# A change to a kernel

A Trainium2 kernel in Tile for eight cores. Each change is traced through the code before it is run; then its result is given, and at the end why.

## The reference

~~~python
import numpy as np
import jax
import jax.numpy as jnp
def _softmax(x, axis=-1):
    return jax.nn.softmax(x, axis=axis)
def _gelu(x):
    return jax.nn.gelu(x, approximate=True)
def _silu(x):
    return jax.nn.silu(x)
def _sigmoid(x):
    return jax.nn.sigmoid(x)
def _layernorm(x, axis=-1, eps=1e-05):
    m = jnp.mean(x, axis=axis, keepdims=True)
    v = jnp.var(x, axis=axis, keepdims=True)
    return (x - m) / jnp.sqrt(v + eps)
def _scatter_add(tgt, idx, src, axis=0):
    return tgt.at[idx].add(src)
def _segment_sum(src, seg, n):
    return jax.ops.segment_sum(src, seg, n)
kernel_name = 'mk_seq_postln_d1_jaxref_r8_bf8921'
def setup_float32(seed: int=0):
    np.random.seed(seed)
    _w = jnp.asarray
    def _L0_attn_setup():
        import jax, jax.numpy as jnp
        import numpy as np
        DIM = 128
        HEADS = 16
        DIM_HEAD = 64
        key = jax.random.key(0)
        ks = jax.random.split(key, 6)
        inner = HEADS * DIM_HEAD
        s = lambda fan_in: 1.0 / np.sqrt(fan_in)
        return {'x': jax.random.normal(ks[0], (4, 512, DIM), dtype=jnp.float32), 'W_qkv': jax.random.normal(ks[1], (DIM, inner * 3), dtype=jnp.float32) * s(DIM), 'W_f': jax.random.normal(ks[2], (DIM_HEAD, DIM_HEAD), dtype=jnp.float32) * s(DIM_HEAD), 'b_f': jax.random.normal(ks[3], (DIM_HEAD,), dtype=jnp.float32) * 0.01, 'W_out': jax.random.normal(ks[4], (inner, DIM), dtype=jnp.float32) * s(inner), 'b_out': jax.random.normal(ks[5], (DIM,), dtype=jnp.float32) * 0.01}
    _L0_attn_in = _L0_attn_setup()
    def _L0_ffn_setup():
        import jax, jax.numpy as jnp
        import numpy as np
        NUM_EXPERTS = 8
        TOP_K = 2
        key = jax.random.key(0)
        ks = jax.random.split(key, 6)
        B, S, D, F = (2, 256, 128, 512)
        E = NUM_EXPERTS
        sd = 1.0 / np.sqrt(D)
        sf = 1.0 / np.sqrt(F)
        return {'x': jax.random.normal(ks[0], (B, S, D), dtype=jnp.float32), 'gate_w': jax.random.normal(ks[1], (E, D), dtype=jnp.float32) * sd, 'w1': jax.random.uniform(ks[2], (F, E, D), dtype=jnp.float32, minval=-sd, maxval=sd), 'b1': jax.random.uniform(ks[3], (E, F), dtype=jnp.float32, minval=-sd, maxval=sd), 'w2': jax.random.uniform(ks[4], (D, E, F), dtype=jnp.float32, minval=-sf, maxval=sf), 'b2': jax.random.uniform(ks[5], (E, D), dtype=jnp.float32, minval=-sf, maxval=sf)}
    _L0_ffn_in = _L0_ffn_setup()
    _d = {'L0_attn_x': _L0_attn_in['x'], 'L0_attn_W_qkv': _L0_attn_in['W_qkv'], 'L0_attn_W_f': _L0_attn_in['W_f'], 'L0_attn_b_f': _L0_attn_in['b_f'], 'L0_attn_W_out': _L0_attn_in['W_out'], 'L0_attn_b_out': _L0_attn_in['b_out'], 'L0_ffn_gate_w': _L0_ffn_in['gate_w'], 'L0_ffn_w1': _L0_ffn_in['w1'], 'L0_ffn_b1': _L0_ffn_in['b1'], 'L0_ffn_w2': _L0_ffn_in['w2'], 'L0_ffn_b2': _L0_ffn_in['b2']}
    _x0 = _d['L0_attn_x']
    _d['L0_attn_x'] = jax.random.normal(jax.random.fold_in(jax.random.key(0), 1), (8, 512, 128), dtype=_x0.dtype)
    del _x0
    return _d
def reference_float32(L0_attn_x, L0_attn_W_qkv, L0_attn_W_f, L0_attn_b_f, L0_attn_W_out, L0_attn_b_out, L0_ffn_gate_w, L0_ffn_w1, L0_ffn_b1, L0_ffn_w2, L0_ffn_b2):
    def _L0_attn_ref(x, W_qkv, W_f, b_f, W_out, b_out):
        import jax, jax.numpy as jnp
        import numpy as np
        DIM = 128
        HEADS = 16
        DIM_HEAD = 64
        B, N, C = x.shape
        H, D = (HEADS, DIM_HEAD)
        qkv = x @ W_qkv
        q, k, v = jnp.split(qkv, 3, axis=-1)
        reshape = lambda t: t.reshape(B, N, H, D).transpose(0, 2, 1, 3)
        q, k, v = (reshape(q), reshape(k), reshape(v))
        fmap = lambda t: jax.nn.relu(t @ W_f + b_f)
        q = fmap(q)
        k = fmap(k)
        kv = jnp.einsum('bhnd,bhne->bhde', k, v)
        out = jnp.einsum('bhnd,bhde->bhne', q, kv)
        k_sum = k.sum(axis=2)
        normalizer = jnp.einsum('bhnd,bhd->bhn', q, k_sum)
        out = out / (normalizer[..., None] + 1e-06)
        out = out.transpose(0, 2, 1, 3).reshape(B, N, H * D)
        return out @ W_out + b_out
    def _L0_ffn_ref(x, gate_w, w1, b1, w2, b2):
        import jax, jax.numpy as jnp
        import numpy as np
        NUM_EXPERTS = 8
        TOP_K = 2
        logits = jnp.einsum('bsd,ed->bse', x, gate_w)
        probs = jax.nn.softmax(logits, axis=-1)
        topk_probs, topk_idx = jax.lax.top_k(probs, TOP_K)
        oh = jax.nn.one_hot(topk_idx, NUM_EXPERTS, dtype=x.dtype)
        h = jnp.einsum('bsd,fed,bske->bskf', x, w1, oh)
        h = h + jnp.take(b1, topk_idx, axis=0)
        h = jax.nn.gelu(h)
        y = jnp.einsum('bskf,def,bske->bskd', h, w2, oh)
        y = y + jnp.take(b2, topk_idx, axis=0)
        out = jnp.sum(y * topk_probs[..., None], axis=-2)
        return out
    x = L0_attn_x
    x = _layernorm(x + _L0_attn_ref(x, L0_attn_W_qkv, L0_attn_W_f, L0_attn_b_f, L0_attn_W_out, L0_attn_b_out), axis=-1)
    x = _layernorm(x + _L0_ffn_ref(x, L0_ffn_gate_w, L0_ffn_w1, L0_ffn_b1, L0_ffn_w2, L0_ffn_b2), axis=-1)
    return x
_drawn_inputs = setup_float32
def setup_float32(seed=0):
    import zlib
    import numpy as np
    out = dict(_drawn_inputs(seed))
    spreads = {}
    factors = {'L0_attn_b_f': 8.0, 'L0_attn_b_out': 4.464, 'L0_ffn_b1': 7.025, 'L0_ffn_b2': 4.959}
    for name, (base, spread) in spreads.items():
        noise = np.random.default_rng([zlib.crc32(name.encode()), seed]).standard_normal(out[name].shape)
        drawn = base * np.exp(spread * noise) if base else spread * noise
        out[name] = jnp.asarray(drawn.astype(out[name].dtype))
    for name, factor in factors.items():
        out[name] = (out[name] * factor).astype(out[name].dtype)
    return out
def setup_inputs():
    return {k: jnp.asarray(v).astype(jnp.bfloat16) for k, v in setup_float32(0).items()}
def reference(**inputs):
    out = reference_float32(**{k: v.astype(jnp.float32) for k, v in inputs.items()})
    return jax.tree.map(lambda v: v.astype(jnp.bfloat16), out)
~~~

## The kernel

This version passes the check below.

~~~python
import concourse.bass as bass
from concourse import mybir
from concourse.masks import make_identity
from collections import deque
from contextlib import ExitStack
F32 = mybir.dt.float32
BF = mybir.dt.bfloat16
A = mybir.ActivationFunctionType
ALU = mybir.AluOpType
AX = mybir.AxisListType
def input_shard_spec():
    return {"L0_attn_x": (("core_a", "core_b", "hbm"), None, None)}
def kernel(tc, ins, outs):
    nc = tc.nc
    x = ins["L0_attn_x"]
    wqkv = ins["L0_attn_W_qkv"]
    wf = ins["L0_attn_W_f"]
    bfv = ins["L0_attn_b_f"]
    wo = ins["L0_attn_W_out"]
    bo = ins["L0_attn_b_out"]
    gw = ins["L0_ffn_gate_w"]
    w1 = ins["L0_ffn_w1"]
    b1 = ins["L0_ffn_b1"]
    w2 = ins["L0_ffn_w2"]
    b2 = ins["L0_ffn_b2"]
    out = outs[0]
    ET = mybir.EngineType
    with ExitStack() as st:
        cp = st.enter_context(tc.sbuf_pool(name="const", bufs=1))
        wk = st.enter_context(tc.sbuf_pool(name="work", bufs=3))
        sm = st.enter_context(tc.sbuf_pool(name="small", bufs=2))
        pp = st.enter_context(tc.psum_pool(name="pp", bufs=1))
        bankA = [pp.tile([128, 1024], F32, name=f"ba{i}") for i in range(2)]
        bankB = [pp.tile([128, 512], F32, name=f"bb{i}") for i in range(4)]
        ring = {"a": 0, "b": 0}
        def C(shape, dt, name):
            return cp.tile(shape, dt, name=name)
        def PA():
            ring["a"] += 1
            return bankA[(ring["a"] - 1) % 2]
        def PB():
            ring["b"] += 1
            return bankB[(ring["b"] - 1) % 4]
        def T16(p, n):
            return p[:].bitcast(BF)[:, 0:n * 128].rearrange("p (t c) -> p t c", t=n)
        xtm = C([128, 4, 128], BF, "xtm")
        xT = C([128, 4, 128], BF, "xT")
        xTn = C([128, 4, 128], BF, "xTn")
        wqkT = C([128, 16, 128], BF, "wqkT")
        wf2 = C([128, 64], BF, "wf2")
        w1n = C([128, 4, 8, 128], BF, "w1n")
        w1s = C([128, 8, 4, 128], BF, "w1s")
        wv = C([128, 1024], BF, "wv")
        wos = C([128, 8, 128], BF, "wos")
        w2T = C([128, 32, 128], BF, "w2T")
        w1T = C([128, 4096], BF, "w1T")
        brep = C([128, 128], BF, "brep")
        nb = C([128, 64], BF, "nb")
        bx = C([128, 2], F32, "bx")
        b512 = C([128, 1], F32, "b512")
        borep = C([128, 128], BF, "borep")
        b2p = C([128, 128], BF, "b2p")
        bgp = C([128, 128], BF, "bgp")
        bgs = C([128, 128], BF, "bgs")
        gwT = C([128, 8], BF, "gwT")
        cst = C([128, 128], BF, "cst")
        ones = C([128, 1], BF, "ones")
        ident = C([128, 128], BF, "ident")
        warm = C([128, 8], F32, "warm")
        wrm = C([128, 128], BF, "wrm")
        sel = C([128, 2], F32, "sel")
        mh = C([128, 4], F32, "mh")
        rec = C([128, 64], BF, "rec")
        kvT = C([128, 8, 128], BF, "kvT")
        x1m = C([128, 4, 129], BF, "x1m")
        gatep = C([128, 4, 128], BF, "gatep")
        wqf = C([128, 2048], BF, "wqf")
        kp = C([128, 4, 1024], BF, "kp")
        qp = C([128, 8, 512], BF, "qp")
        qs = C([128, 8, 512], BF, "qs")
        Kd = C([128, 8, 2], BF, "Kd")
        gt = C([128, 1024], BF, "gt")
        rn = C([128, 64], F32, "rn")
        M = C([128, 8, 128], BF, "M")
        x1T = C([128, 4, 128], BF, "x1T")
        acc = C([128, 4, 128], F32, "acc")
        accb = C([128, 4, 128], F32, "accb")
        gate = C([128, 4, 8], F32, "gate")
        of = C([128, 4, 128], BF, "of")
        every = [C([64, 8, 2, 128], BF, f"every{h}") for h in range(4)]
        ms = st.enter_context(ExitStack())
        ms.enter_context(tc.manual_schedule(engines={ET.PE, ET.Activation, ET.DVE, ET.Pool, ET.SP}))
        nc.sync.dma_start(out=wqkT[:, 8:16, :], in_=wqkv[:, 1024:2048], transpose=True)
        nc.scalar.dma_start(out=wf2[:], in_=wf[:, :].unsqueeze(0).broadcast_to([2, 64, 64]))
        nc.scalar.dma_start(out=xtm[:], in_=x[0].rearrange("(p t) c -> p t c", t=4))
        nc.vector.memset(warm[:], 0.0)
        nc.scalar.activation(warm[:], warm[:], A.Gelu_apprx_tanh)
        nc.vector.memset(wrm[:], 0.0)
        nc.vector.memset(cst[:], 1.0 / 128)
        nc.vector.memset(ones[:], 1.0)
        nc.vector.memset(bgp[:], 0.0)
        nc.vector.memset(bgs[:], 0.0)
        nc.vector.memset(b2p[:], 0.0)
        nc.gpsimd.dma_start(out=brep[:], in_=bfv[:].unsqueeze(0).unsqueeze(0).broadcast_to([128, 2, 64]))
        make_identity(nc, ident[:])
        nc.gpsimd.dma_start(out=bgp[0:32, :], in_=b1[:, :].rearrange("e (t f) -> (e t) f", f=128))
        nc.gpsimd.dma_start(out=bgp[32:40, :], in_=gw[:, :])
        nc.gpsimd.dma_start(out=borep[:], in_=bo[:].unsqueeze(0).broadcast_to([128, 128]))
        nc.gpsimd.dma_start(out=b2p[0:8, :], in_=b2[:, :])
        nc.sync.dma_start(out=wqkT[:, 0:8, :], in_=wqkv[:, 0:1024], transpose=True)
        w1r = w1[:, :, :].rearrange("(t p) e d -> p t e d", p=128)
        for h in range(2):
            nc.sync.dma_start(out=w1n[:, :, 4 * h:4 * h + 4, :], in_=w1r[:, :, 4 * h:4 * h + 4, :])
        nc.sync.dma_start(out=wv[:], in_=wqkv[:, 2048:3072])
        nc.sync.dma_start(out=wos[:], in_=wo[:, :].rearrange("(j p) c -> p j c", p=128))
        nc.vector.memset(sel[:], 0.0)
        nc.vector.memset(sel[0:64, 0:1], 1.0)
        nc.vector.memset(sel[64:128, 1:2], 1.0)
        nc.vector.memset(mh[:], -0.5)
        nc.vector.memset(kvT[:], 0.0)
        nc.vector.memset(x1m[:], 1.0)
        nc.vector.memset(gatep[:], 0.0)
        pw = bankB[3]
        for i in range(27):
            nc.tensor.matmul(pw[:, 0:128], wrm[:], wrm[:], start=True, stop=True)
        wqf4 = wqf[:].rearrange("p (g j r d) -> p g r j d", g=2, r=2, d=64)
        def fold(g, dst):
            for b in range(8):
                for r in range(2):
                    rs = slice(64 * r, 64 * r + 64)
                    nc.tensor.matmul(dst[r][:, b * 64:(b + 1) * 64], wqkT[rs, g * 8 + b, :], wf2[rs, :], start=True, stop=True)
        pfk = [bankB[0], bankB[1]]
        fold(1, pfk)
        pbc = bankB[3]
        nc.tensor.matmul(pbc[:, 0:1], brep[:], cst[:, 0:1], start=True, stop=True)
        nc.vector.tensor_scalar(nb[:], brep[:, 0:64], -1.0, None, ALU.mult)
        pxt = T16(bankB[2], 4)
        for t in range(4):
            nc.tensor.transpose(pxt[:, t], xtm[:, t], ident[:])
        pfk4 = [p[:].rearrange("p (j d) -> p j d", j=8) for p in pfk]
        nc.scalar.activation(wqf4[:, 1, 0, 0:4], pfk4[0][:, 0:4], A.Copy)
        nc.scalar.activation(wqf4[:, 1, 0, 4:8], pfk4[0][:, 4:8], A.Copy)
        nc.vector.tensor_copy(wqf4[:, 1, 1, 0:4], pfk4[1][:, 0:4])
        for t in range(4):
            nc.tensor.matmul(pbc[:, 1:2], xtm[:, t], ones[:], start=(t == 0), stop=(t == 3))
        nc.vector.tensor_copy(bx[:], pbc[:, 0:2])
        bcol, xcol = bx[:, 0:1], bx[:, 1:2]
        nc.vector.tensor_copy(xT[:], pxt)
        nc.vector.tensor_copy(wqf4[:, 1, 1, 4:8], pfk4[1][:, 4:8])
        for m in range(2):
            nc.gpsimd.tensor_copy(
                xTn[:, 2 * m:2 * m + 2].rearrange("p o (r q) -> p o r q", r=2),
                xT[:, 2 * m:2 * m + 2].rearrange("p r (q o) -> p o r q", o=2))
        xT2 = xTn[:].rearrange("p t n -> p (t n)")
        nc.gpsimd.tensor_copy(bgs[0:32, :], bgp[0:32, :])
        nc.gpsimd.tensor_tensor(bgs[32:40, 1:128], bgp[32:40, 0:127], bgp[32:40, 127:128].broadcast_to([8, 127]), ALU.subtract)
        for i in range(4):
            nc.tensor.matmul(bankA[1][:, 0:128], wrm[:], wrm[:], start=True, stop=True)
        pfq = bankA[0]
        fold(0, [pfq[:, 0:512], pfq[:, 512:1024]])
        pfq4 = pfq[:].rearrange("p (r j d) -> p r j d", r=2, d=64)
        for hj in range(2):
            nc.scalar.activation(wqf4[:, 0, :, 4 * hj:4 * hj + 4], pfq4[:, :, 4 * hj:4 * hj + 4], A.Copy)
        nb8 = nb[:].unsqueeze(1).broadcast_to([128, 8, 64])
        def ksum(g, t):
            for j in range(4 * g, 4 * g + 4):
                nc.tensor.matmul(pks[:, 4 * j + t:4 * j + t + 1], kp[:, t, j * 128:(j + 1) * 128], ones[:], start=True, stop=True)
        def GT(g, *ts):
            for t in ts:
                nc.tensor.matmul(pG[g][:, 0:512], xtm[:, t], kp[:, t, g * 512:(g + 1) * 512], start=(t == 0), stop=(t == 3))
        def gt_ev(g):
            nc.vector.scalar_tensor_tensor(
                gt[:, g * 512:(g + 1) * 512].rearrange("p (h d) -> p h d", h=8), brep[:, 0:64].unsqueeze(1).broadcast_to([128, 8, 64]), xcol,
                pG[g][:].rearrange("p (h d) -> p h d", h=8), ALU.mult, ALU.add)
        def kq_k(i, b):
            g, t = divmod(i, 4)
            pk = bankB[b]
            nc.tensor.matmul(pk[:], xT[:, t], wqf[:, 1024 + g * 512:1024 + (g + 1) * 512], start=True, stop=True)
            nc.vector.tensor_tensor(
                kp[:, t, g * 512:(g + 1) * 512].rearrange("p (h d) -> p h d", h=8),
                pk[:].rearrange("p (h d) -> p h d", h=8), nb8, ALU.max)
        def kq_q(i):
            pq = bankA[(i + 1) % 2]
            for j in (2 * i, 2 * i + 1):
                nc.tensor.matmul(pq[:, 512 * (j % 2):512 * (j % 2) + 512], wqf[:, j * 128:(j + 1) * 128], xT2, start=True, stop=True)
            nc.scalar.activation(qp[:, 2 * i:2 * i + 2].rearrange("p j n -> p (j n)"), pq[:], A.Relu, bias=bcol)
        def dummy(n):
            for i in range(n):
                nc.tensor.matmul(bankA[1][:, 0:128], wrm[:], wrm[:], start=True, stop=True)
        pG = [bankB[3], bankB[1]]
        kq_k(0, 0)
        kq_k(1, 2)
        kq_k(2, 1)
        kq_q(0)
        kq_k(3, 0)
        kq_q(1)
        pbg = T16(bankB[3], 1)[:, 0]
        nc.tensor.transpose(pbg, bgs[:], ident[:])
        nc.vector.tensor_copy(w1s[:, :, :, 0:1].rearrange("p e t o -> p (e t o)"), pbg[:, 0:32])
        nc.vector.tensor_copy(gwT[:], pbg[:, 32:40])
        kq_k(4, 2)
        kq_k(5, 1)
        kq_q(2)
        GT(0, 0, 1)
        kq_k(6, 0)
        GT(0, 2)
        kq_k(7, 2)
        GT(0, 3)
        gt_ev(0)
        kq_q(3)
        pks = bankB[0][:, 0:32]
        for t in range(4):
            ksum(0, t)
        GT(1, 0, 1)
        for t in range(4):
            ksum(1, t)
        GT(1, 2, 3)
        w2f = w2[:, :, :].rearrange("d e f -> d (e f)")
        for q in range(4):
            e0_, e1_ = 2 * q, 2 * q + 2
            nc.gpsimd.tensor_tensor(
                w1s[:, e0_:e1_, :, 1:128].rearrange("p e t d -> p t e d"),
                w1n[:, :, e0_:e1_, 0:127],
                w1n[:, :, e0_:e1_, 127:128].broadcast_to([128, 4, 2, 127]),
                ALU.subtract,
            )
            nc.sync.dma_start(
                out=w1T[:, q * 1024:(q + 1) * 1024].rearrange("p (b f) -> p b f", f=128),
                in_=w1s[:, e0_:e1_].rearrange("p e t d -> p (e t d)"),
                transpose=True,
            )
            if q < 2:
                nc.sync.dma_start(out=w2T[:, q * 16:(q + 1) * 16, :], in_=w2f[:, q * 2048:(q + 1) * 2048], transpose=True)
        nc.vector.tensor_scalar(b512[:], bcol, 512.0, None, ALU.mult)
        ks1 = C([128, 8], F32, "ks1")
        nc.vector.reduce_sum(ks1[:], pks.rearrange("p (j t) -> p j t", t=4), axis=AX.X)
        nc.vector.scalar_tensor_tensor(
            Kd[:], ks1[:].unsqueeze(2).broadcast_to([128, 8, 2]), b512[:, 0:1],
            sel[:].unsqueeze(1).broadcast_to([128, 8, 2]), ALU.add, ALU.mult)
        ring["b"] = 2
        pkv = {}
        def kv_mm(g):
            pkv[g] = PB()
            for j in range(4):
                jj = 4 * g + j
                nc.tensor.matmul(pkv[g][:, j * 128:(j + 1) * 128], wv[:, jj * 128:(jj + 1) * 128], gt[:, jj * 128:(jj + 1) * 128], start=True, stop=True)
        def kv_ev(g):
            p3 = pkv[g][:].rearrange("p (j d) -> p j d", j=4)
            sl = slice(4 * g, 4 * g + 4)
            nc.scalar.activation(kvT[0:64, sl, 0:64], p3[0:64, :, 0:64], A.Copy)
            nc.scalar.activation(kvT[64:128, sl, 64:128], p3[64:128, :, 64:128], A.Copy)
        Mf = M[:].rearrange("p j c -> p (j c)")
        def M_mm(g):
            p = bankA[g]
            for j in range(4):
                jj = 4 * g + j
                nc.tensor.matmul(p[:, j * 128:(j + 1) * 128], kvT[:, jj], wos[:, jj], start=True, stop=True)
            nc.scalar.activation(Mf[:, g * 512:(g + 1) * 512], p[:, 0:512], A.Copy)
        def norm(ts):
            n0, n1 = 16 * ts[0], 16 * ts[-1] + 16
            pn = PB()
            for t in ts:
                for j in range(8):
                    c = 16 * t - n0 + 2 * j
                    nc.tensor.matmul(pn[:, c:c + 2], qp[:, j, t * 128:(t + 1) * 128], Kd[:, j], start=True, stop=True)
            def ev():
                nc.vector.tensor_scalar_add(rn[:, n0:n1], pn[:, 0:n1 - n0], 1e-6)
                with nc.allow_low_precision(reason="bf16 matmul operand"):
                    nc.vector.reciprocal(rec[:, n0:n1], rn[:, n0:n1])
            return ev
        pf = [None] * 4
        def bcast(t):
            p = T16(PB(), 8)
            for j in range(8):
                for r in range(2):
                    c = t * 16 + 2 * j + r
                    nc.tensor.transpose(p[64 * r:64 * r + 64, j], rec[:, c:c + 1].broadcast_to([128, 64]), ident[:])
            tok = slice(t * 128, (t + 1) * 128)
            return lambda: nc.vector.tensor_tensor(qs[:, :, tok], qp[:, :, t * 128:(t + 1) * 128], p, ALU.mult)
        def final(t):
            p = PA() if t < 2 else PB()
            o = p[:, 0:128]
            pf[t] = o
            nc.tensor.matmul(o, xT2[:, t * 128:(t + 1) * 128], ident[:], start=True, stop=False)
            nc.tensor.matmul(o, cst[:], borep[:], start=False, stop=False)
            for j in range(8):
                nc.tensor.matmul(o, qs[:, j, t * 128:(t + 1) * 128], M[:, j], start=False, stop=(j == 7))
        mvs = {}
        def bn(key, src):
            bst = sm.tile([128, 6], F32, name="bst")
            nc.vector.bn_stats(bst[:], src)
            mvs[key] = bst
        def agg(key):
            bst = mvs.pop(key)
            mv = sm.tile([128, 2], F32, name="mv")
            ve = sm.tile([128, 1], F32, name="ve")
            rstd = sm.tile([128, 1], F32, name="rstd")
            nc.vector.bn_aggr(mv[:], bst[:])
            nc.vector.tensor_scalar_add(ve[:], mv[:, 1:2], 1e-5)
            nc.gpsimd.tensor_tensor(rstd[:], ve[:], mh[:, 0:1], ALU.pow)
            mvs[key] = (mv, rstd)
        def stats(key, src):
            bn(key, src)
            agg(key)
        def apply1(t):
            mv, rstd = mvs.pop(("a", t))
            nc.vector.tensor_scalar(x1m[:, t, 1:129], pf[t], mv[:, 0:1], rstd[:, 0:1], ALU.subtract, ALU.mult)
        pts = {}
        def trP(t):
            pts[t] = pt = T16(PB(), 1)[:, 0]
            nc.tensor.transpose(pt, x1m[:, t, 0:128], ident[:])
        def trC(t):
            nc.vector.tensor_copy(x1T[:, t], pts.pop(t))
        def tr(t):
            trP(t)
            trC(t)
        kv_mm(0)
        kv_ev(0)
        n0 = norm([0])
        gt_ev(1)
        n0()
        norm([1, 2, 3])()
        kv_mm(1)
        kv_ev(1)
        m0 = bcast(0)
        M_mm(0)
        M_mm(1)
        m0()
        bcast(1)()
        m2 = bcast(2)
        ring["a"] = 0
        final(0)
        m2()
        bn(("a", 0), pf[0])
        m3 = bcast(3)
        final(1)
        agg(("a", 0))
        m3()
        final(2)
        bn(("a", 1), pf[1])
        apply1(0)
        agg(("a", 1))
        final(3)
        tr(0)
        bn(("a", 2), pf[2])
        rt = {}
        def logits(hf):
            rt[hf] = pl = PB()
            for tt in range(2):
                nc.tensor.matmul(pl[:, tt * 8:(tt + 1) * 8], x1T[:, 2 * hf + tt], gwT[:], start=True, stop=True)
        def router(hf):
            ts = slice(2 * hf, 2 * hf + 2)
            S = [128, 2, 8]
            mx, z, mk, th, den, dr, ex = (sm.tile(S, F32, name=n) for n in ("mx", "z", "mk", "th", "den", "dr", "ex"))
            sme = sm.tile([128, 2], F32, name="sme")
            smr = sm.tile([128, 2], F32, name="smr")
            pl3 = rt[hf][:, 0:16].rearrange("p (t e) -> p t e", t=2)
            def s0():
                for tt in range(2):
                    nc.vector.max(mx[:, tt], pl3[:, tt])
            def s1():
                nc.vector.tensor_tensor(z[:], pl3, mx[:, :, 0:1].broadcast_to(S), ALU.subtract)
                nc.vector.tensor_tensor(mk[:], pl3, mx[:, :, 1:2].broadcast_to(S), ALU.is_ge)
                nc.scalar.activation(th[:], z[:], A.Tanh, scale=0.5)
            def s2():
                nc.vector.tensor_scalar(den[:], th[:], -1.0, 1.0, ALU.mult, ALU.add)
            def s3():
                nc.vector.reciprocal(dr[:], den[:])
            def s4():
                nc.vector.scalar_tensor_tensor(ex[:], th[:], 1.0, dr[:], ALU.add, ALU.mult)
            def s5():
                nc.vector.reduce_sum(sme[:], ex[:], axis=AX.X)
            def s6():
                nc.vector.reciprocal(smr[:], sme[:])
            def s7():
                for tt in range(2):
                    nc.vector.scalar_tensor_tensor(gate[:, 2 * hf + tt], ex[:, tt], smr[:, tt:tt + 1], mk[:, tt], ALU.mult, ALU.mult)
                nc.gpsimd.tensor_copy(gatep[:, ts, 0:8], gate[:, ts])
            return [s0, s1, s2, s3, s4, s5, s6, s7]
        gTs = C([128, 4, 128], BF, "gTs")
        b2s = {}
        pgts = {}
        def b2T(hf):
            pgts[hf] = pgt = T16(PB(), 2)
            for tt in range(2):
                nc.tensor.transpose(pgt[:, tt], gatep[:, 2 * hf + tt], ident[:])
        def b2C(hf):
            nc.vector.tensor_copy(gTs[:, 2 * hf:2 * hf + 2], pgts.pop(hf))
        def b2M(t):
            b2s[t] = PB()
            nc.tensor.matmul(b2s[t][:, 0:128], gTs[:, t], b2p[:], start=True, stop=True)
            if t % 2:
                nc.scalar.activation(accb[:, t], b2s.pop(t)[:, 0:128], A.Copy)
        outv = out[:, :, :].rearrange("b (q o m r) c -> q b m o (r c)", o=2, m=2, r=2)
        hs_, hTs, ys = {}, {}, {}
        def H(s):
            t, ep = divmod(s, 4)
            p = PA()
            for r in range(2):
                for ft in range(4):
                    i = (2 * ep + r) * 4 + ft
                    nc.tensor.matmul(p[:, (r * 4 + ft) * 128:(r * 4 + ft + 1) * 128], w1T[:, i * 128:(i + 1) * 128], x1T[:, t], start=True, stop=True)
            hs_[s] = p
        def G(s):
            hT = wk.tile([128, 8, 128], BF, name="hT")
            nc.scalar.activation(hT[:].rearrange("p f n -> p (f n)"), hs_.pop(s)[:], A.Gelu_apprx_tanh)
            hTs[s] = hT
        def Y(s):
            t, ep = divmod(s, 4)
            hT = hTs.pop(s)
            y = PB()
            ys[s] = [y[:, 0:128], y[:, 128:256] if s < 15 else PB()[:, 0:128]]
            for r in range(2):
                for ft in range(4):
                    nc.tensor.matmul(ys[s][r], hT[:, r * 4 + ft, :], w2T[:, (2 * ep + r) * 4 + ft, :], start=(ft == 0), stop=(ft == 3))
        fill = deque()
        def filler():
            for _ in range(2 if len(fill) > 4 else 1):
                if fill:
                    fill.popleft()()
        def AC(s):
            t, ep = divmod(s, 4)
            y = ys.pop(s)
            for r in range(2):
                e = 2 * ep + r
                a_ = (acc, accb)[r][:, t]
                if e == 1 and t % 2 == 0:
                    nc.vector.tensor_scalar(a_, y[r], gate[:, t, e:e + 1], None, ALU.mult)
                else:
                    in1 = x1m[:, t, 1:129] if e == 0 else a_
                    nc.vector.scalar_tensor_tensor(a_, y[r], gate[:, t, e:e + 1], in1, ALU.mult, ALU.add)
                filler()
        def ln2_steps(t):
            key = ("b", t)
            st_ = {}
            def add():
                nc.vector.tensor_tensor(acc[:, t], acc[:, t], accb[:, t], ALU.add)
            def ag():
                bst = mvs[key]
                st_["mv"] = mv = sm.tile([128, 2], F32, name="mv")
                nc.vector.bn_aggr(mv[:], bst[:])
            def pw_():
                mv = st_["mv"]
                ve = sm.tile([128, 1], F32, name="ve")
                rstd = sm.tile([128, 1], F32, name="rstd")
                nc.vector.tensor_scalar_add(ve[:], mv[:, 1:2], 1e-5)
                nc.gpsimd.tensor_tensor(rstd[:], ve[:], mh[:, 0:1], ALU.pow)
                mvs[key] = (mv, rstd)
            def ap():
                LN2(t)
                send(t)
            skip = [lambda: None] * (2 if t < 3 else 0)
            return [add, lambda: bn(key, acc[:, t]), ag, pw_] + skip + [ap]
        def LN2(t):
            mv, rstd = mvs.pop(("b", t))
            nc.vector.tensor_scalar(of[:, t], acc[:, t], mv[:, 0:1], rstd[:, 0:1], ALU.subtract, ALU.mult)
        H(0)
        G(0)
        apply1(1)
        agg(("a", 2))
        trP(1)
        bn(("a", 3), pf[3])
        trC(1)
        agg(("a", 3))
        H(1)
        G(1)
        ring["b"] = 0
        logits(0)
        r0 = router(0)
        r0[0]()
        r0[1]()
        apply1(2)
        trP(2)
        r0[2]()
        r0[3]()
        trC(2)
        r0[4]()
        r0[5]()
        apply1(3)
        r0[6]()
        r0[7]()
        H(2)
        G(2)
        Y(0)
        AC(0)
        H(3)
        G(3)
        trP(3)
        fill.append(lambda: trC(3))
        Y(1)
        AC(1)
        H(4)
        G(4)
        Y(2)
        AC(2)
        b2T(0)
        fill.append(lambda: b2C(0))
        H(5)
        G(5)
        Y(3)
        AC(3)
        cc = st.enter_context(tc.collective(replica_groups=[list(range(8))], shared_outs=[ev[:] for ev in every], sems=4))
        def send(t):
            inc = 0
            for r in range(2):
                inc += cc.remote_dma_broadcast_einops(every[t][:, :, r], of[64 * r:64 * r + 64, t], remote_sem=cc.sems[t], repeat="R p f -> S p R f")
            cc.wait_inc(cc.sems[t], inc, acquire=[every[t][:]])
            nc.sync.dma_start(out=outv[:, :, t // 2, t % 2], in_=every[t][:].rearrange("q b r c -> q b (r c)"))
        def b2add(t):
            nc.vector.tensor_tensor(accb[:, t], accb[:, t], b2s.pop(t)[:, 0:128], ALU.add)
        for s in range(4, 16):
            if s + 2 < 16:
                H(s + 2)
                G(s + 2)
            if s == 4:
                b2M(1)
            if s == 5:
                b2M(0)
                fill.append(lambda: b2add(0))
                logits(1)
                fill.extend(router(1))
            if s == 8:
                b2T(1)
                fill.appendleft(lambda: b2C(1))
            Y(s)
            if s in (10, 11):
                b2M(s - 8)
            if s == 10:
                fill.append(lambda: b2add(2))
            if s == 15:
                fill.clear()
            AC(s)
            if s == 5:
                fill.extend(ln2_steps(0))
            if s in (7, 11):
                fill.extend(ln2_steps(s // 4))
        for f in ln2_steps(3):
            f()
~~~

## The check

Each version is built for the chip and then run in the instruction-level simulator with its race detector on. The run must end, and the outputs must be finite and agree with the reference within bounds. A version can fail by a data race, a semaphore race, a deadlock, NaN or inf, wrong values, a read of memory that it has not written, or a refusal by the build. The simulator fills memory that was never written with NaN and refuses most reads of bytes that still belong to an earlier tile. Tile gives a tile its slot at its first write; tiles of one tag take their slots in the order in which the code first writes them, while other ready work may be reordered; a deadlock over slots is found when the kernel is built.

## Change 1, to the kernel above

~~~diff
--- before.py
+++ after.py
@@ -322,8 +322,8 @@
         norm([1, 2, 3])()
         kv_mm(1)
         kv_ev(1)
+        M_mm(0)
         m0 = bcast(0)
-        M_mm(0)
         M_mm(1)
         m0()
         bcast(1)()
@@ -337,12 +337,14 @@
         agg(("a", 0))
         m3()
         final(2)
+        apply1(0)
+        trP(0)
         bn(("a", 1), pf[1])
-        apply1(0)
+        final(3)
+        trC(0)
         agg(("a", 1))
-        final(3)
-        tr(0)
         bn(("a", 2), pf[2])
+        agg(("a", 2))
         rt = {}
         def logits(hf):
             rt[hf] = pl = PB()
@@ -386,11 +388,11 @@
                 nc.tensor.transpose(pgt[:, tt], gatep[:, 2 * hf + tt], ident[:])
         def b2C(hf):
             nc.vector.tensor_copy(gTs[:, 2 * hf:2 * hf + 2], pgts.pop(hf))
-        def b2M(t):
-            b2s[t] = PB()
-            nc.tensor.matmul(b2s[t][:, 0:128], gTs[:, t], b2p[:], start=True, stop=True)
-            if t % 2:
-                nc.scalar.activation(accb[:, t], b2s.pop(t)[:, 0:128], A.Copy)
+        def b2M(*ts):
+            p = PB()
+            for i, t in enumerate(ts):
+                nc.tensor.matmul(p[:, 128 * i:128 * i + 128], gTs[:, t], b2p[:], start=True, stop=True)
+            nc.scalar.activation(accb[:, ts[0]:ts[-1] + 1].rearrange("p t c -> p (t c)"), p[:, 0:128 * len(ts)], A.Copy)
         outv = out[:, :, :].rearrange("b (q o m r) c -> q b m o (r c)", o=2, m=2, r=2)
         hs_, hTs, ys = {}, {}, {}
         def H(s):
@@ -418,23 +420,26 @@
             for _ in range(2 if len(fill) > 4 else 1):
                 if fill:
                     fill.popleft()()
+        first_b = {0: 6, 1: 1, 2: 3, 3: 1}
         def AC(s):
             t, ep = divmod(s, 4)
             y = ys.pop(s)
+            if s == 14:
+                merge(nc.vector, t)
             for r in range(2):
                 e = 2 * ep + r
-                a_ = (acc, accb)[r][:, t]
-                if e == 1 and t % 2 == 0:
-                    nc.vector.tensor_scalar(a_, y[r], gate[:, t, e:e + 1], None, ALU.mult)
-                else:
-                    in1 = x1m[:, t, 1:129] if e == 0 else a_
-                    nc.vector.scalar_tensor_tensor(a_, y[r], gate[:, t, e:e + 1], in1, ALU.mult, ALU.add)
+                in1 = a_ = acc[:, t]
+                if e == 0:
+                    in1 = x1m[:, t, 1:129]
+                elif e == first_b[t] or (e > first_b[t] and e % 2 and t > 0 and s < 14):
+                    in1 = a_ = accb[:, t]
+                nc.vector.scalar_tensor_tensor(a_, y[r], gate[:, t, e:e + 1], in1, ALU.mult, ALU.add)
                 filler()
+        def merge(eng, t):
+            eng.tensor_tensor(acc[:, t], acc[:, t], accb[:, t], ALU.add)
         def ln2_steps(t):
             key = ("b", t)
             st_ = {}
-            def add():
-                nc.vector.tensor_tensor(acc[:, t], acc[:, t], accb[:, t], ALU.add)
             def ag():
                 bst = mvs[key]
                 st_["mv"] = mv = sm.tile([128, 2], F32, name="mv")
@@ -449,55 +454,56 @@
             def ap():
                 LN2(t)
                 send(t)
-            skip = [lambda: None] * (2 if t < 3 else 0)
-            return [add, lambda: bn(key, acc[:, t]), ag, pw_] + skip + [ap]
+            if t < 3:
+                return [lambda: merge(nc.gpsimd, t), lambda: None, lambda: bn(key, acc[:, t]), ag, pw_, ap]
+            return [lambda: bn(key, acc[:, t]), ag, pw_, ap]
         def LN2(t):
             mv, rstd = mvs.pop(("b", t))
-            nc.vector.tensor_scalar(of[:, t], acc[:, t], mv[:, 0:1], rstd[:, 0:1], ALU.subtract, ALU.mult)
+            eng = nc.gpsimd if t < 3 else nc.vector
+            eng.tensor_scalar(of[:, t], acc[:, t], mv[:, 0:1], rstd[:, 0:1], ALU.subtract, ALU.mult)
         H(0)
         G(0)
         apply1(1)
-        agg(("a", 2))
         trP(1)
         bn(("a", 3), pf[3])
         trC(1)
         agg(("a", 3))
         H(1)
         G(1)
-        ring["b"] = 0
+        ring["b"] = 3
         logits(0)
         r0 = router(0)
-        r0[0]()
-        r0[1]()
+        for f in r0[0:3]:
+            f()
         apply1(2)
-        trP(2)
-        r0[2]()
         r0[3]()
-        trC(2)
         r0[4]()
-        r0[5]()
         apply1(3)
-        r0[6]()
-        r0[7]()
+        for f in r0[5:]:
+            f()
+        ring["b"] = 1
         H(2)
         G(2)
         Y(0)
         AC(0)
         H(3)
         G(3)
+        trP(2)
+        fill.append(lambda: trC(2))
+        Y(1)
+        AC(1)
         trP(3)
         fill.append(lambda: trC(3))
-        Y(1)
-        AC(1)
         H(4)
         G(4)
         Y(2)
         AC(2)
         b2T(0)
-        fill.append(lambda: b2C(0))
+        b2C(0)
         H(5)
         G(5)
         Y(3)
+        b2M(0, 1)
         AC(3)
         cc = st.enter_context(tc.collective(replica_groups=[list(range(8))], shared_outs=[ev[:] for ev in every], sems=4))
         def send(t):
@@ -506,29 +512,24 @@
                 inc += cc.remote_dma_broadcast_einops(every[t][:, :, r], of[64 * r:64 * r + 64, t], remote_sem=cc.sems[t], repeat="R p f -> S p R f")
             cc.wait_inc(cc.sems[t], inc, acquire=[every[t][:]])
             nc.sync.dma_start(out=outv[:, :, t // 2, t % 2], in_=every[t][:].rearrange("q b r c -> q b (r c)"))
-        def b2add(t):
-            nc.vector.tensor_tensor(accb[:, t], accb[:, t], b2s.pop(t)[:, 0:128], ALU.add)
         for s in range(4, 16):
             if s + 2 < 16:
                 H(s + 2)
                 G(s + 2)
             if s == 4:
-                b2M(1)
-            if s == 5:
-                b2M(0)
-                fill.append(lambda: b2add(0))
                 logits(1)
                 fill.extend(router(1))
             if s == 8:
                 b2T(1)
-                fill.appendleft(lambda: b2C(1))
+                b2C(1)
             Y(s)
-            if s in (10, 11):
-                b2M(s - 8)
-            if s == 10:
-                fill.append(lambda: b2add(2))
+            if s == 8:
+                b2M(2)
+            if s == 11:
+                b2M(3)
             if s == 15:
-                fill.clear()
+                while fill:
+                    fill.popleft()()
             AC(s)
             if s == 5:
                 fill.extend(ln2_steps(0))
~~~

### Trace

1. The hunks in order.
 - `M_mm(0)` moves ahead of `bcast(0)`: PE order, bankA[0].
 - `apply1(0)` moves before `bn(("a", 1), pf[1])`, `trP(0)` moves before `final(3)`, `trC(0)` follows it, and `agg(("a", 2))` moves up: bankB order and the `mv`, `rstd`, `ve`, `bst` tags.
 - `b2M(*ts)` puts one or two products in one bank and always copies to `accb`.
 - `AC` routes by `first_b`; `merge` replaces `add`.
 - `ln2_steps` has a new list; merge and LN2 go to gpsimd for t<3.
 - The prologue resets `ring["b"]` to 3, then 1, and moves `trP(2)`, `trP(3)`, `b2C(0)`, `b2M(0, 1)`.
 - The loop drops `b2add`, calls `b2C(1)` at once, and drains `fill` at s=15.

2. `M_mm(0)` reads `kvT[:, 0:4]` and `wos`. Does it run ahead of a writer? `kv_ev(0)` and `kv_ev(1)` are both written earlier, and the off-diagonal zeros come from the early memset. The last user of bankA[0] is a `kq_q` activation, also earlier. `bcast(0)` transposes `rec` and touches nothing that `M_mm(0)` writes. `final(0)` still takes bankA[0] after the copy into `Mf`.

3. Ring b by hand from `ring["b"] = 2`: kv_mm(0) bank 2, norm([0]) 3, norm([1,2,3]) 0, kv_mm(1) 1, bcast 0..3 on 2, 3, 0, 1, final(2) on 2. Now trP(0) takes 3, final(3) takes 0, trP(1) takes 1. Does final(3) land on something still needed? Bank 0 held bcast(2), read by `m2()` earlier. Bank 3 held bcast(1), read at once by its lambda. Bank 1 held bcast(3), read by `m3()`. So the swap moves `pf[3]` to bank 0, and the later resets must protect banks 0 and 2.

4. `ring["b"] = 3` gives logits(0) bank 3; its former content was read by `trC(0)`. The old reset to 0 would have hit `pf[3]`; 3 does not. `apply1(2)` and `apply1(3)` read banks 2 and 0 with no PB call in between. Then `ring["b"] = 1`: Y(0) bank 1 (trC(1) done), trP(2) bank 2 (apply1(2) done), Y(1) bank 3 (router(0) s0 and s1 done), trP(3) bank 0 (apply1(3) done), Y(2) bank 1, b2T(0) 2, Y(3) 3, b2M(0,1) 0, logits(1) 1, Y(4) 2. Deferred reads: trC(2) pops in AC(1) and trC(3) in AC(2), each before its bank returns. Router(1) s0 and s1 pop together in the first filler of AC(4). For the middle trip s=8: b2T(1) 2, Y(8) 3, b2M(2) 0. At the end each Y is consumed by the next AC. No bank is retaken with a reader still to be written.

5. BankA: H(0) takes bankA[0] after bn(a0) and `apply1(0)`; H(1) takes bankA[1] after `apply1(1)`. The `hT` tag has 3 slots: G(5) needs the slot of hT(2), and Y(2) precedes it; in the loop s, s+1 and s+2 are live. That fits.

6. Does the earlier `agg(("a", 2))` exhaust the two slots of `mv` and `rstd`? a0 is released by `apply1(0)`, written before agg(a1). At agg(a2) the live ones are a1 and a2. agg(a3) follows `apply1(1)`, which frees a1; then a2 and a3 live until `apply1(2)` and `apply1(3)`. Every awaited release stands earlier in the order, so no slot cycle exists. The `bst` tiles alternate without a third one alive.

7. `b2M(0, 1)`: two matmuls with start=True in one bank, columns 0:128 and 128:256. Does the second clear spoil the first? The Trainium skill's PSUM page says the flag clears bits over the bank and not data; neither product accumulates afterwards, so both survive. The activation copies [128,256] float32 to contiguous `accb[:, 0:2]`, written after both matmuls, and Tile serializes the two engines within that bank. Inputs `gTs[:, 0:2]` come from `b2C(0)` just earlier, after router(0) s7 filled `gatep`.

8. AC routing per t, with `accb` starting as the b2 term.
 - t=0: e 0..5 and 7 go to acc, e=6 to accb in AC(3). `b2M(0, 1)` stands before AC(3), so accb is written.
 - t=1: e=1, 3, 5, 7 to accb from s=4, already seeded.
 - t=2: e=1 to acc, e=3 to accb at s=9; `b2M(2)` at s=8 precedes it. e=5, 7 to accb.
 - t=3: `b2M(3)` at s=11; e=1, 3 to accb in s=12, 13. At s=14 `merge(nc.vector, t)` adds them, and `s < 14` sends e=5, 7 to acc.
 
 Is any expert lost or doubled? Each e appears once and b2 once per t. For t=3 the merge follows the last accb write, and ln2_steps(3) has no second merge.

9. Fill count. s=4: 8 router steps, two pops twice, 4 left. s=5: 2 left, then 6 more, 8. s=6: the first filler pops router s6 and s7; the second pops merge(0) and a blank, 4 left. s=7: bn, ag, 2 left; ln2_steps(1) makes 8. s=8: `b2T(1)` reads `gatep[:, 2:4]`, filled at s=6, and AC(8) finds `gate[:, 2]` filled. AC(8) pops pw_, ap, merge(1), blank; s=9 bn, ag; s=10 pw_, ap. s=11 adds 6: s=12 pops three, s=13 two, s=14 the last `ap`. At s=15 the queue is empty, so the drain loop does nothing and no send is dropped.

10. merge(0) runs after AC(5), merge(1) after AC(7), merge(2) after AC(11): all after their last accumulations. `bn` on DVE reads acc written by Pool; cross-engine order is Tile's, by recorded accesses.

11. Pool legality: merge is float32 SBUF on SBUF; LN2 reads `acc`, `mv[:, 0:1]`, `rstd[:, 0:1]` and writes bf16 `of`, all SBUF. The rule that GpSimd cannot reach PSUM is not touched. All operands stay on their own partitions, so the skill's GPSIMD warning about one Q7 core reading another core's partitions does not bite. The Trainium skill does not say whether Pool's tensor_scalar takes two pointer scalars; its account of pointer scalars is for DVE. That is a residual build risk. `send(t)` reads `of` after LN2, with the usual tracked dependency. The collective's issuing engine is not visible; every core still sends before it waits.

12. x1T: `trC(2)` in AC(1) and `trC(3)` in AC(2) precede logits(1) at s=4 and H(8) at s=6. `logits(0)` follows `trC(0)` and `trC(1)`. Router(0) finishes s7 before AC(0). ACT's Tanh stands after G(1), whose H(1) needs only work written earlier, so no engine cycle appears.

13. Nothing found leads to a fault. The riskiest access is `pf[3]`, now in bank 0; `ring["b"] = 3` keeps logits off it until `apply1(3)`. The next is the seeding of `accb[:, 0]`, closed by `b2M(0, 1)` before `AC(3)`. The forecast is a pass, with some doubt about gpsimd's tensor_scalar at the build.

Verdict before the run: it passes the check (chance of passing: 85 in 100).

### Result

The version passed the check.

## Why change 1 passed

A near version gave wrong values:

~~~text
AssertionError: relative error 5.627520e-01 > 2e-2
assert 0.5627520187540653 < 0.02
~~~

From that version to this one (the hunks that bear on the fault; 4 others are left out):

~~~diff
--- before.py
+++ after.py
@@ -421,22 +421,21 @@
                 if fill:
                     fill.popleft()()
-        def b2add(t):
-            if t in b2s:
-                nc.vector.tensor_tensor(accb[:, t], accb[:, t], b2s.pop(t)[:, 0:128], ALU.add)
+        first_b = {0: 6, 1: 1, 2: 3, 3: 1}
         def AC(s):
             t, ep = divmod(s, 4)
             y = ys.pop(s)
-            if ep == 3:
-                b2add(t)
-                nc.vector.tensor_tensor(acc[:, t], acc[:, t], accb[:, t], ALU.add)
+            if s == 14:
+                merge(nc.vector, t)
             for r in range(2):
                 e = 2 * ep + r
-                a_ = (acc, accb)[r if ep < 3 else 0][:, t]
-                if e == 1 and t < 3:
-                    nc.vector.tensor_scalar(a_, y[r], gate[:, t, e:e + 1], None, ALU.mult)
-                else:
-                    in1 = x1m[:, t, 1:129] if e == 0 else a_
-                    nc.vector.scalar_tensor_tensor(a_, y[r], gate[:, t, e:e + 1], in1, ALU.mult, ALU.add)
+                in1 = a_ = acc[:, t]
+                if e == 0:
+                    in1 = x1m[:, t, 1:129]
+                elif e == first_b[t] or (e > first_b[t] and e % 2 and t > 0 and s < 14):
+                    in1 = a_ = accb[:, t]
+                nc.vector.scalar_tensor_tensor(a_, y[r], gate[:, t, e:e + 1], in1, ALU.mult, ALU.add)
                 filler()
+        def merge(eng, t):
+            eng.tensor_tensor(acc[:, t], acc[:, t], accb[:, t], ALU.add)
         def ln2_steps(t):
             key = ("b", t)
@@ -470,5 +471,5 @@
         H(1)
         G(1)
-        ring["b"] = 0
+        ring["b"] = 3
         logits(0)
         r0 = router(0)
@@ -518,15 +520,11 @@
                 logits(1)
                 fill.extend(router(1))
-            if s in (5, 6):
-                b2M(s - 5)
-                fill.append(lambda t=s - 5: b2add(t))
             if s == 8:
                 b2T(1)
-                fill.appendleft(lambda: b2C(1))
+                b2C(1)
             Y(s)
-            if s == 9:
+            if s == 8:
                 b2M(2)
-                fill.append(lambda: b2add(2))
-            if s == 10:
+            if s == 11:
                 b2M(3)
             if s == 15:
@@ -534,5 +532,7 @@
                     fill.popleft()()
             AC(s)
-            if s % 4 == 3 and s < 15:
+            if s == 5:
+                fill.extend(ln2_steps(0))
+            if s in (7, 11):
                 fill.extend(ln2_steps(s // 4))
         for f in ln2_steps(3):
~~~

The easiest place to break is `pf[3]`. With `trP(0)` before `final(3)`, the bankB ring puts `trP(0)` on bank 3 and `final(3)` on bank 0. `apply1(3)` reads it only after the first router steps, so `ring["b"] = 3` must keep `logits(0)` off bank 0. Bank 3's transpose has been copied by `trC(0)`.

The near version has `ring["b"] = 0`. No printed hunk moves `trP(0)` or `final(3)`, so there `logits(0)` writes 16 columns over `pf[3]` before `apply1(3)` normalizes it. Tile keeps that written order, so the result is finite and wrong, with no race.

The near version has a second fault. It queues LN2 only under `if s % 4 == 3 and s < 15` in a loop starting at 4, so only `ln2_steps(1)` and `ln2_steps(2)` are queued, and `ln2_steps(3)` follows. `LN2(0)` and `send(0)` never run; a quarter of the output is not produced. The passing version has `if s == 5` with `fill.extend(ln2_steps(0))`. Its b2 term for tile 0 also came after the merge in `AC(3)`, though that tile was never sent.

The message names no location. The error is finite, so the unwritten quarter of the output did not read as NaN; if it reads as zero and the error is a norm ratio, that alone gives about 0.5, and 16 of 128 wrong columns in another quarter lift it to roughly 0.56. That split is likely, not run. The deciding rules come from the code.

The trace in hindsight. The forecast was right. Steps 3 and 4 decided it: `pf[3]` in bank 0, and "The old reset to 0 would have hit `pf[3]`; 3 does not", which the near version's code bears out. Step 9's count, with `ln2_steps(0)` queued at s=5 and every `ap` popped by s=14, closes the missing send. Step 8 closes the b2 seed for tile 0 through `b2M(0, 1)` before `AC(3)`. Step 11 left Pool's `tensor_scalar` with two pointer scalars open; the pass settles that the build and simulator accept it, not what the chip does. Step 11 also left the collective's issuing engine open, as it is not printed.

To carry over. When a hand-reset PSUM ring is reordered, recompute which bank each still-unread tile sits in before every reset, here `pf[3]` until `apply1(3)`. When deferred work is requeued, check that each tile's finishing steps are queued exactly once, after its last accumulation.
